# A change to a kernel

A Trainium2 kernel in raw Bass. Each change is traced through the code before it is run; then its result is given, and at the end why.

## The inputs

From the reference program:

~~~python
kernel_name = 'mk_adj_preln_d1_adj_256_972561'
_drawn_inputs = setup_inputs
def setup_inputs(seed: int = 0):
    np.random.seed(seed)
    _w = jnp.asarray
    def _rec_inputs():
        import jax
        import jax.numpy as jnp
        _gk = jax.random.key(seed)
        x = -0.0005207 + 1.001 * jax.random.normal(jax.random.fold_in(_gk, 1), (8192, 256), jnp.float32)
        _a = jax.random.bernoulli(jax.random.fold_in(_gk, 2), 0.000976562, (8192, 8192))
        adj = _a.astype(jnp.int32)
        return x, adj
    x, adj = _rec_inputs()
    def _L0_gnn_setup():
        import jax, jax.numpy as jnp
        import numpy as np
        MIN_NORM = 1e-15
        EPS = 1e-07
        MASK_FILL = -9000000000000000.0
        def logmap0(x, c):
            K = 1.0 / c
            sqrtK = K ** 0.5
            y = x[:, 1:]
            y_norm = jnp.clip(jnp.linalg.norm(y, axis=-1, keepdims=True), MIN_NORM)
            theta = jnp.clip(x[:, :1] / sqrtK, 1.0 + EPS)
            res = sqrtK * jnp.arccosh(theta) * y / y_norm
            return jnp.concatenate([jnp.zeros_like(x[:, :1]), res], axis=1)
        def proj(x, c):
            K = 1.0 / c
            y = x[:, 1:]
            x0 = jnp.sqrt(K + jnp.sum(y * y, axis=-1, keepdims=True))
            return jnp.concatenate([x0, y], axis=1)
        def expmap0(u, c):
            K = 1.0 / c
            sqrtK = K ** 0.5
            x = u[:, 1:]
            x_norm = jnp.clip(jnp.linalg.norm(x, axis=-1, keepdims=True), MIN_NORM)
            theta = x_norm / sqrtK
            res = jnp.concatenate([sqrtK * jnp.cosh(theta), sqrtK * jnp.sinh(theta) * x / x_norm], axis=1)
            return proj(res, c)
        key = jax.random.key(seed)
        k1, k2, k3, k4, k5 = jax.random.split(key, 5)
        N, D_in, D_out = (8192, 256, 256)
        x = jax.random.normal(k1, (N, D_in), dtype=jnp.float32)
        adj = jax.random.randint(k2, (N, N), 0, 2, dtype=jnp.int32)
        W_gcn = jax.random.normal(k3, (D_in - 1, D_out - 1), dtype=jnp.float32)
        std_w = 1.414 * (2.0 / (D_out + D_out)) ** 0.5
        W_att = jax.random.normal(k4, (D_out, D_out), dtype=jnp.float32) * std_w
        std_a = 1.414 * (2.0 / (2 * D_out + 1)) ** 0.5
        a_att = jax.random.normal(k5, (2 * D_out, 1), dtype=jnp.float32) * std_a
        return {'x': x, 'adj': adj, 'k': 1, 'W_gcn': W_gcn, 'W_att': W_att, 'a_att': a_att}
    _L0_gnn_all = _L0_gnn_setup()
    _L0_gnn_in = {k: v for k, v in _L0_gnn_all.items() if k in ('W_gcn', 'W_att', 'a_att', )}
    del _L0_gnn_all
    return {
        "x": x,
        "adj": adj,
        "L0_gnn_W_gcn": _L0_gnn_in["W_gcn"],
        "L0_gnn_W_att": _L0_gnn_in["W_att"],
        "L0_gnn_a_att": _L0_gnn_in["a_att"],
    }
def setup_inputs(seed=0):
    import zlib
    import numpy as np
    out = dict(_drawn_inputs(seed))
    spreads = {}
    factors = {}
    for name, (base, spread) in spreads.items():
        noise = np.random.default_rng([zlib.crc32(name.encode()), seed]).standard_normal(out[name].shape)
        drawn = base * np.exp(spread * noise) if base else spread * noise
        out[name] = jnp.asarray(drawn.astype(out[name].dtype))
    for name, factor in factors.items():
        out[name] = (out[name] * factor).astype(out[name].dtype)
    return out
~~~

## The kernel

This version passes the check below. Parts that the changes do not touch are left out, as marked.

~~~python
import math
from contextlib import ExitStack
import concourse.bass as bass
from concourse import mybir
ALU = mybir.AluOpType
ACT = mybir.ActivationFunctionType
AX = mybir.AxisListType
F32 = mybir.dt.float32
BF16 = mybir.dt.bfloat16
F16 = mybir.dt.float16
U32 = mybir.dt.uint32
I32 = mybir.dt.int32
P = 128
# ... lines 14 to 26 left out
def after(eng, sem, value):
    if not (isinstance(value, int) and value <= 0):
        eng.wait_ge(sem, value)
class Chain:
    def __init__(self, eng, sem, base):
        self.eng, self.sem, self.base, self.n = eng, sem, base, 0
    def __call__(self, ins):
        ins.then_inc(self.sem, 1)
        self.n += 1
        self.settle()
    def go(self, ins):
        ins.then_inc(self.sem, 1)
        self.n += 1
    def settle(self, but=0):
        self.eng.wait_ge(self.sem, self.base + self.n - but)
def gnn_kernel(nc, x, adj, w_gcn, w_att, a_att, out):
    N, D = x.shape
    DH = D // P
    NQ = N // QUAD
    TILES = N // P
    PAIRS = TILES // 2
    CHUNKS = 8
    CT = TILES // CHUNKS
    CP = CT // 2
    IB = 512
    BLOCKS = N // IB
    G32 = IB // B32
    QTR = 4
    QN = NQ // QTR
    UNITS = 2 * QTR
    UT = TILES // UNITS
    UM = UT // 2
    SLOTS = 2 * UT
    RT = IB // P
    with ExitStack() as ctx:
        def sb(name, shape, dt):
            return ctx.enter_context(nc.sbuf_tensor(name, shape, dt))
        def pb(name, shape, dt=F32):
            return ctx.enter_context(nc.psum_tensor(name, shape, dt))
        def sem(name):
            return ctx.enter_context(nc.semaphore(name))
        xz = sb("xz", [P, TILES * D], F32)
        xz_t = xz[:, :].rearrange("p (t d) -> p t d", d=D)
        LOADF = G32 * QN // 2
        NRAW = 2
        raw = [sb(f"raw{i}", [P, G32 * QN], BF16)[:, :] for i in range(NRAW)]
        raw += [xz[:, i * LOADF:(i + 1) * LOADF].bitcast(BF16) for i in range(QTR - NRAW)]
# ... lines 74 to 93 stand in the diff
        ones = sb("ones", [P, P], F32)
        diag = sb("diag", [P, DH, P], F32)
        hmean = sb("hmean", [P, D], F32)
        junk_v = sb("junk_v", [P, 2, D], F32)
        junk_a = sb("junk_a", [P, D], F32)
# ... lines 99 to 101 left out
        (rstd, nbias, q0, ny2, n2, c_, n_, a_, r_, w_, beta, gs, gr, tv, tmp64, tmp65) = [s64[:, i, :] for i in range(16)]
        sc = sb("sc", [P, 16], F32)
        e8 = sb("e8", [P, 16, 8], F32)
        h32 = gbuf[:, :].bitcast(F32).rearrange("p (t d) -> p t d", d=D)
        wide = ms[:, :, :].bitcast(F32)
# ... lines 107 to 117 stand in the diff
        x_loaded = [sem(f"x_loaded{c}") for c in range(CHUNKS)]
        prep_ready = sem("prep_ready")
        prep_multiplied = sem("prep_multiplied")
# ... lines 121 to 124 left out
        h_ready = sem("h_ready")
        h_transposed = sem("h_transposed")
        hT_copied = sem("hT_copied")
        z_multiplied = sem("z_multiplied")
        z_copied = sem("z_copied")
        z_squared = sem("z_squared")
        v_step = sem("v_step")
        r_ready = sem("r_ready")
        v_chunk = sem("v_chunk")
        v_norm = sem("v_norm")
        v_root = sem("v_root")
# ... lines 136 to 142 stand in the diff
        beta_ready = sem("beta_ready")
        w_ready = sem("w_ready")
        node_sum = sem("node_sum")
        split_high = sem("split_high")
        split_high_a = sem("split_high_a")
        split = sem("split")
        cf_ready = sem("cf_ready")
# ... lines 150 to 156 left out
        top_spread = sem("top_spread")
        logit_ready = sem("logit_ready")
        weight_ready = sem("weight_ready")
        adj_loaded = [sem(f"adj_loaded{i}") for i in range(QTR)]
        is_set = sem("is_set")
# ... lines 162 to 170 stand in the diff
        elu_squared = sem("elu_squared")
        ln_arg = sem("ln_arg")
# ... lines 173 to 180 left out
        x_nodes = x.rearrange("(a m w e) d -> a w m (e d)", a=QUAD, w=B32, e=2)
        x_rows = x.rearrange("(b k p) d -> b p k d", k=RT, p=P)
# ... lines 183 to 189 stand in the diff
            return sum(high_by_act(i) == by_act for i in range(t + 1))
        block = ctx.enter_context(nc.Block())
        @block.sync
        def _(sp):
# ... lines 194 to 200 left out
            def load_rows(j, b):
                sp.dma_start(xt[b][:, :, :], x_rows[j, :, :, :]).then_inc(xt_loaded[b], 16)
            def store_rows(j, b):
                sp.wait_ge(rows_ready, j + 1)
                sp.dma_start(out_rows[j, :, :, :], xt[b][:, :, :]).then_inc(stored[b], 16)
# ... lines 206 to 230 left out
        def _(pool):
# ... lines 232 to 245 left out
            with pool.If(is_wide == 0):
                for q in range(NRAW, QTR):
                    pool.wait_ge(split, (q - NRAW + 1) * (TILES // QTR))
                    load_adj(0, q)
                with pool.Fori(1, BLOCKS) as ib:
                    for q in range(QTR):
                        pool.wait_ge(transposed, ib * UNITS + (2 * (q + 1) - UNITS))
# ... lines 253 to 259 left out
        def _(act):
            def deviation(c):
                act.wait_ge(var_ready, c + 1)
# ... lines 263 to 295 stand in the diff
            act.dma_start(a2b[:, :], a_att[D:2 * D, :].rearrange("d o -> o d").to_broadcast([P, D])).then_inc(weights_loaded, 16)
            act.wait_ge(consts_set, 4)
            act.dma_start(wa[:, 0, 0:D], w_att[1:P + 1, :]).then_inc(weights_loaded, 16)
            act.dma_start(wa[0:P - 1, 1, 0:D], w_att[P + 1:D, :]).then_inc(weights_loaded, 16)
            act.dma_start(wg[1:P, 0, 0:D - 1], w_gcn[0:P - 1, :]).then_inc(weights_loaded, 16)
            act.dma_start(wg[:, 1, 0:D - 1], w_gcn[P - 1:D - 1, :]).then_inc(weights_loaded, 16)
            deviation(0)
            act.wait_ge(stats_ready, 1)
# ... lines 304 to 309 stand in the diff
            act.activation(ny2, ny2, ACT.Sqrt).then_inc(node_a, 1)
            act.wait_ge(node_v, 4)
            act.activation(n_, n2, ACT.Sqrt).then_inc(node_a, 1)
            act.wait_ge(node_v, 7)
            act.activation(w_, tv, ACT.Exp, bias=sc[:, 4:5]).then_inc(node_a, 1)
            def scale_unit(ib, u):
                n = ib * UNITS + u
                act.wait_ge(transposed, n + 1)
                if not (isinstance(ib, int) and ib == 0 and u < 2):
                    act.wait_ge(multiplied, (n - 1) * UT)
                mv = mT[u % 2][:, :, :, :].bitcast(BF16)
                for j in range(UT):
                    src = mv[:, j // 2, :, :].rearrange("p g (i e) -> p (g i) e", e=2)[:, :, j % 2]
                    act.activation(ms[:, (u % 2) * UT + j, :], src, ACT.Copy,
                                   scale=beta[:, u * UT + j:u * UT + j + 1]).then_inc(scaled, 1)
# ... lines 325 to 334 left out
            def square_rows(j, b, serial=False):
                for k in range(RT):
# ... lines 337 to 339 left out
                    act.activation(junk_a[:, 0:D - 1], hrow[:, k, 1:D], ACT.Square,
                                   accum_out=e8[:, 0, k:k + 1]).then_inc(elu_squared, 1)
# ... lines 342 to 355 left out
            def main(ib, b, prev, prev2, last=False):
                for u in range(UNITS):
                    if isinstance(ib, int) and ib == 0 and 1 <= u < UNITS - 1:
                        high_parts(range((u + 1) * UT, (u + 2) * UT))
                    scale_unit(ib, u)
                    if prev2 and u in late:
                        late[u](ib - 2, b)
                    if prev and u in (early_last if last else early):
                        (early_last if last else early)[u](ib - 1, 1 - b)
            act.wait_ge(flag_ready, 1)
            is_wide = act.value_load(wide_flag[0:1, 0:1])
            with act.If(is_wide == 0):
                act.wait_ge(beta_ready, 1)
                main(0, 0, False, False)
                main(1, 1, True, False)
                with act.Fori(0, BLOCKS // 2 - 2) as k:
                    for b in range(2):
                        main(2 * k + 2 + b, b, True, True)
# ... lines 374 to 382 stand in the diff
                with act.Fori(0, BLOCKS) as j:
                    for t in range(TILES):
                        act.wait_ge(logit_ready, j * TILES + (t + 1))
                        act.activation(weight[t % 2], weight[t % 2], ACT.Exp).then_inc(weight_ready, 1)
# ... lines 387 to 389 left out
                    tanh_rows(j, 0)
                    cosh_rows(j, 0)
# ... lines 392 to 401 stand in the diff
                for h in range(DH):
                    for e in range(2):
                        i = pe.transpose(hTp[k % 2][:, (h * 2 + e) * P:(h * 2 + e + 1) * P],
                                         hb[k % 2][:, e, h * P:(h + 1) * P], ident[:, :])
# ... lines 406 to 423 stand in the diff
            pe.wait_ge(node_v, 5)
# ... lines 425 to 525 stand in the diff
                for t in ts:
                    i = dve.bn_stats(st[:, t, :], xz_t[:, c * CT + t, :])
                own.go(i)
# ... lines 529 to 539 left out
            def variance_eps():
                own.settle()
                dve.tensor_scalar(ve, v, LN_EPS, None, ALU.add).then_inc(var_ready, 1)
# ... lines 543 to 551 left out
            def time_shift(c):
# ... lines 553 to 555 left out
                own.go(dve.tensor_tensor(q0[:, cols], q0[:, cols], nbias[:, cols], ALU.add))
            def time_clip(c):
                cols = slice(c * CT, (c + 1) * CT)
# ... lines 559 to 573 stand in the diff
                else:
                    step.settle()
                    dve.scalar_tensor_tensor(out=tmp64, in0=q0, scalar=1.0, in1=tmp65, op0=ALU.add, op1=ALU.mult)\
                       .then_inc(node_v, 1)
            def q_sum():
# ... lines 579 to 585 stand in the diff
                q = u // 2
# ... lines 587 to 590 left out
                if not (isinstance(ib, int) and ib == 0 and u < 2):
                    dve.wait_ge(scaled, (n - 1) * UT)
# ... lines 593 to 601 left out
            bias(0)
# ... lines 603 to 608 stand in the diff
            mean_square()
            variance()
            variance_eps()
            for c in range(CHUNKS):
                for k in range(CP):
                    n = c * CP + k
                    one = c < CHUNKS - 1
                    two = c < CHUNKS - 2
# ... lines 617 to 624 left out
                    if k == 1 and two:
# ... lines 626 to 632 stand in the diff
                        dve.wait_ge(q_ready, CHUNKS)
# ... lines 634 to 637 left out
                    if k == 0 and two:
                        statistics(c + 2, range(2, 4))
                    if k == 1 and two:
# ... lines 641 to 647 stand in the diff
                        q_square(1)
# ... lines 649 to 657 left out
            dve.wait_ge(z_squared, TILES)
            dve.tensor_scalar(n2, n2, NORM_FLOOR2, None, ALU.max).then_inc(node_v, 1)
# ... lines 660 to 664 left out
            step.go(dve.tensor_tensor(a_, c_, n_, ALU.mult))
            dve.wait_ge(node_v, 2)
            step.go(dve.reciprocal(tmp64, n_))
# ... lines 668 to 674 stand in the diff
            dve.tensor_reduce(sc[:, 2:3], a_, AX.X, ALU.max)
            step.settle()
            dve.tensor_scalar(sc[:, 1:2], sc[:, 1:2], -1.0, None, ALU.mult).then_inc(node_v, 1)
            dve.wait_ge(node_p, 1)
            step(dve.tensor_reduce(sc[0:3, 3:4], pm2[0:3, 0:P], AX.X, ALU.max))
# ... lines 680 to 686 stand in the diff
            dve.tensor_scalar(wide_flag[:, :], sc[:, 12:13], WIDE_T, None, ALU.is_gt).then_inc(flag_ready, 1)
            def split_tiles(ts):
# ... lines 689 to 692 left out
                for t in ts:
# ... lines 694 to 697 left out
                    dve.scalar_tensor_tensor(out=g[:, t, 1, :], in0=xz_t[:, t, :], scalar=gr[:, t:t + 1],
                                             in1=g[:, t, 0, :], op0=ALU.mult, op1=ALU.subtract).then_inc(split, 1)
            def root(own, dst, arg, half):
# ... lines 701 to 703 left out
                for _ in range(3):
# ... lines 705 to 742 stand in the diff
                    dve.scalar_tensor_tensor(out=hrow[:, k, :], in0=erow[b][:, k, :], scalar=-1.0, in1=hrow[:, k, :],
                                             op0=ALU.add, op1=ALU.add).then_inc(elu_ready, 1)
            def elu_norm(j):
# ... lines 746 to 750 left out
                dve.tensor_tensor(e8[:, 5, 0:RT], e8[:, 7, 0:RT], e8[:, 7, RT:2 * RT], ALU.add).then_inc(ln_arg, 1)
# ... lines 752 to 776 left out
            def finish(j, pair, b):
# ... lines 778 to 780 left out
                dve.wait_ge(xt_loaded[b], (pair + 1) * 16)
# ... lines 782 to 790 left out
                dve.scalar_tensor_tensor(out=xt[b][:, :, 0], in0=ch, scalar=0.5, in1=xt[b][:, :, 0],
                                         op0=ALU.mult, op1=ALU.add).then_inc(rows_ready, 1)
                assert own.n == N_FIN
            def mean_row():
# ... lines 795 to 816 stand in the diff
                        normalise(ib - 1, 1 - b, range(RT) if last else (0, 1))
                    if prev2 and u == 5:
                        sigmoid(ib - 2, b)
                    if prev and u == (5 if last else 7):
                        elu(ib - 1, 1 - b)
                    if prev and u == 6 and not last:
                        normalise(ib - 1, 1 - b, (2, 3))
                    if prev2 and u == (6 if last else 7):
                        finish(ib - 2, pair - 1, b)
                    if last and u == 6:
                        elu_norm(ib - 1)
                    if last and u == 7:
                        tanh_scale(ib - 1)
            dve.wait_ge(flag_ready, 1)
            is_wide = dve.value_load(wide_flag[0:1, 0:1])
            with dve.If(is_wide == 0):
# ... lines 833 to 841 left out
                def wide_block(j):
# ... lines 843 to 857 left out
                    for u in range(UNITS):
                        turn_wide(u)
                        for i in range(UT):
                            logits(u, i)
                            ins = dve.tensor_tensor(best, best, logit, ALU.max)
                            if u * UT + i < TILES - 1:
# ... lines 864 to 875 stand in the diff
                            t = u * UT + i
                            logits(u, i)
                            if t >= 2:
                                dve.wait_ge(multiplied, j * TILES + (t - 1))
# ... lines 880 to 886 stand in the diff
                    tanh_scale(j)
                    sigmoid(j, 0)
                    finish(j, j, 0)
                def column_reciprocals():
# ... lines 891 to 894 left out
                    dve.tensor_tensor(cf[:, :, 2], tmp65, cf[:, :, 1], ALU.subtract).then_inc(cf_ready, 1)
                for u in range(UNITS):
# ... lines 897 to 900 left out
                    else:
                        split_tiles(range(u * UT, u * UT + UM))
                    split_tiles(range(u * UT + UM, (u + 1) * UT))
# ... lines 904 to 909 stand in the diff
                        main(2 * k + 2 + b, k + 1, b, True, True)
                main(BLOCKS - 2, BLOCKS // 2 - 1, 0, True, True)
# ... lines 912 to 918 stand in the diff
                elu(j, 1)
# ... lines 920 to 923 left out
            with dve.Else():
# ... lines 925 to 927 left out
                dve.memset(hmean[:, :], 0.0).then_inc(v_wide_set, 1)
# ... lines 929 to 931 left out
                dve.wait_ge(v_wide_set, TILES + 1)
                dve.sem_inc(wide_free, 1)
# ... lines 934 to 951 left out
~~~

## The check

Each version is built for the chip and then run in the instruction-level simulator with its race detector on. The run must end, and the outputs must be finite and agree with the reference within bounds. A version can fail by a data race, a semaphore race, a deadlock, NaN or inf, wrong values, a read of memory that it has not written, or a refusal by the build. The simulator fills memory that was never written with NaN and refuses most reads of bytes that still belong to an earlier tile.

## Change 1, to the kernel above

~~~diff
--- before.py
+++ after.py
@@ -74,20 +74,20 @@
         rest = (QTR - NRAW) * LOADF
         def row_buffer(i):
             return xz[:, rest + i * RT * D:rest + (i + 1) * RT * D]
-        uT = row_buffer(0).rearrange("p (h i) -> p h i", h=DH)
-        hrow, *erow = [row_buffer(i).rearrange("p (k d) -> p k d", d=D) for i in (1, 2, 3)]
-        xt = [row_buffer(i).rearrange("p (k d) -> p k d", d=D) for i in (4, 5)]
+        hrow, *erow = [row_buffer(i).rearrange("p (k d) -> p k d", d=D) for i in (0, 1, 2)]
+        xt = [row_buffer(i).rearrange("p (k d) -> p k d", d=D) for i in (3, 4)]
         gbuf = sb("gbuf", [P, TILES * 2 * D], F16)
         g = gbuf[:, :].rearrange("p (t s d) -> p t s d", s=2, d=D)
         ring = gbuf[:, 0:4 * 4 * D * 2].bitcast(F32)
         hb = [ring[:, i * 2 * D:(i + 1) * 2 * D].rearrange("p (e d) -> p e d", e=2) for i in range(2)]
         hT = [ring[:, (2 + i) * 2 * D:(3 + i) * 2 * D].rearrange("p (h e j) -> p h e j", h=DH, e=2) for i in range(2)]
-        prep = gbuf[:, 4 * 4 * D * 2:4 * 4 * D * 2 + 4 * D].bitcast(F32)
-        a2b, ub = prep[:, 0:D], prep[:, D:2 * D]
+        prep = gbuf[:, 4 * 4 * D * 2:4 * 4 * D * 2 + 10 * D].bitcast(F32)
+        a2b = prep[:, 0:D]
+        wa = prep[:, D:3 * D].rearrange("p (h d) -> p h d", h=DH)
+        wgT = prep[:, 3 * D:5 * D].rearrange("p (h d) -> p h d", h=DH)
         mT = [sb(f"mT{i}", [P, UM, G32, B32], U32) for i in range(2)]
         ms = sb("ms", [P, SLOTS, IB], BF16)
-        wg = sb("wg", [P, DH, D], F32)
-        wa = sb("wa", [P, DH, D + 1], F32)
+        wg = sb("wg", [P, DH, 2 * D - 1], F32)
         wide_flag = sb("wide_flag", [P, 1], I32)
         cf = sb("cf", [P, TILES, 3], BF16)
         ident = sb("ident", [P, P], F32)
@@ -107,11 +107,11 @@
         fill, logit, best, top_row = [wide[:, 2 * i:2 * i + 2, :].rearrange("p a b -> p (a b)") for i in range(4)]
         weight = [wide[:, 2 * i:2 * i + 2, :].rearrange("p a b -> p (a b)") for i in (4, 5)]
         diag_top = wide[:, 12:14, :].rearrange("p a b -> p (a b)")
-        acc = [[pb(f"acc{b}{h}", [P, IB]) for h in range(DH)] for b in range(2)]
-        hp = [pb(f"hp{i}", [P, 512]) for i in range(RT)]
-        pm, pm2 = hp[3], hp[2]
-        hTp = [acc[0][i] for i in range(2)]
-        zp = [acc[1][i] for i in range(2)]
+        acc = [[pb(f"acc{b}{k}", [P, 2 * D]) for k in range(RT)] for b in range(2)]
+        pm, pm2 = acc[1][2], acc[1][3]
+        hTp = acc[0][0:2]
+        zp = [acc[0][2:4], acc[1][0:2]]
+        wide_turn, wide_top = acc[1][0:2]
         consts_set = sem("consts_set")
         ident_cleared = sem("ident_cleared")
         weights_loaded = sem("weights_loaded")
@@ -136,7 +136,7 @@
         v_scale = sem("v_scale")
         v_sig = sem("v_sig")
         v_fin = sem("v_fin")
-        a_step = sem("a_step")
+        h_squared = sem("h_squared")
         node_v = sem("node_v")
         node_a = sem("node_a")
         node_p = sem("node_p")
@@ -162,9 +162,7 @@
         transposed = sem("transposed")
         scaled = sem("scaled")
         multiplied = sem("multiplied")
-        acc_copied = sem("acc_copied")
-        projected = sem("projected")
-        hp_read = sem("hp_read")
+        acc_read = sem("acc_read")
         neg_ready = sem("neg_ready")
         exp_ready = sem("exp_ready")
         elu_ready = sem("elu_ready")
@@ -183,7 +181,7 @@
         out_rows = out.rearrange("(b k p) d -> b p k d", k=RT, p=P)
         adj_v = adj.rearrange("(b g i) (a n) -> b a i g n", g=G32, i=B32, a=QUAD)
         VCH = 10
-        N_NORM, N_ROOT, N_SCALE, N_SIG, N_FIN = 12, 12, 2, 2 * 4 + 11, 4
+        N_NORM, N_NORM_WIDE, N_ROOT, N_SCALE, N_SIG, N_FIN = 18, 14, 12, 2, 2 * 4 + 11, 4
         def high_by_act(t):
             return t >= 2 * UT and t % UM >= UM // 2
         def highs(t, by_act):
@@ -263,33 +261,34 @@
                 act.activation(c16[:, 5, :], c16[:, 4, :], ACT.Sqrt).then_inc(sd_ready, 1)
             def h_tiles(n, k):
                 after(act, h_transposed, n - 1)
-                after(act, a_step, 2 * (n - 1))
+                after(act, h_squared, 2 * (n - 1))
                 for e in range(2):
                     t = 2 * n + e
                     act.activation(hb[k % 2][:, e, :], xz_t[:, t, :], ACT.Relu,
                                    bias=nbias[:, t:t + 1], scale=rstd[:, t:t + 1]).then_inc(h_ready, 1)
-            def h_square(n, k):
-                act.wait_ge(h_ready, 2 * n + 2)
+            def z_square(n):
                 for t in (2 * n, 2 * n + 1):
-                    after(act, a_step, t)
-                    act.activation(junk_a[:, 0:D - 1], hb[k % 2][:, t % 2, 1:D], ACT.Square,
-                                   accum_out=ny2[:, t:t + 1]).then_inc(a_step, 1)
+                    act.wait_ge(z_multiplied, t + 1)
+                    after(act, z_squared, t)
+                    act.activation(junk_a[:, 0:D - 1], zp[n % 2][t % 2][:, 0:D - 1], ACT.Square,
+                                   accum_out=n2[:, t:t + 1]).then_inc(z_squared, 1)
             def hT_copy(n, k):
                 act.wait_ge(h_transposed, n + 1)
-                after(act, z_multiplied, n - 1)
+                after(act, z_multiplied, 2 * (n - 1))
                 act.activation(hT[k % 2], hTp[k % 2][:, :].rearrange("p (h e j) -> p h e j", h=DH, e=2),
                                ACT.Copy).then_inc(hT_copied, 1)
             def node_chunk(c, last=False):
                 for k in range(CP):
                     n = c * CP + k
+                    hT_copy(n, k)
                     if k == CP - 1 and not last:
                         act.wait_ge(stats_ready, c + 2)
                     if not (last and k == CP - 1):
                         h_tiles(n + 1, k + 1)
-                    h_square(n, k)
+                    if n > 0:
+                        z_square(n - 1)
                     if k == 1 and not last:
                         deviation(c + 1)
-                    hT_copy(n, k)
                     if k == 0 and last:
                         act.wait_ge(node_v, 1)
                         act.activation(tmp64, tmp64, ACT.Sqrt).then_inc(node_a, 1)
@@ -304,6 +303,7 @@
             h_tiles(0, 0)
             for c in range(CHUNKS):
                 node_chunk(c, last=(c == CHUNKS - 1))
+            z_square(PAIRS - 1)
             act.wait_ge(node_v, 2)
             act.activation(c_, c_, ACT.Ln).then_inc(node_a, 1)
             act.wait_ge(node_v, 3)
@@ -374,9 +374,6 @@
                 main(BLOCKS - 2, 0, True, True)
                 main(BLOCKS - 1, 1, True, True, last=True)
                 cosh_rows(BLOCKS - 2, 0)
-                act.wait_ge(multiplied, BLOCKS * TILES)
-                act.wait_ge(projected, (BLOCKS - 1) * RT)
-                act.activation(uT[:, DH - 1, :], acc[1][DH - 1][:, :], ACT.Copy).then_inc(acc_copied, 1)
                 for f in (*early.values(), *late.values()):
                     f(BLOCKS - 1, 1)
             with act.Else():
@@ -392,10 +389,20 @@
         @block.tensor
         def _(pe):
             pe.wait_ge(consts_set, 4)
-            pe.wait_ge(prep_ready, 1)
-            for h in range(DH):
-                pe.matmul(pm[:, h * P:(h + 1) * P], ones[:, :], diag[:, h, :], start=True, stop=True)\
-                  .then_inc(prep_multiplied, 1)
+            def turn_weights():
+                pe.wait_ge(weights_loaded, 16 * 5)
+                for m in range(DH):
+                    for h in range(DH):
+                        i = pe.transpose(pm[:, m * D + h * P:m * D + (h + 1) * P], wg[:, h, m * P:(m + 1) * P],
+                                         ident[:, :])
+                i.then_inc(prep_multiplied, 1)
+            def join_weights():
+                pe.wait_ge(prep_ready, 1)
+                for h in range(DH):
+                    for m in range(DH):
+                        i = pe.matmul(pm2[:, h * D:(h + 1) * D], wgT[:, m, h * P:(h + 1) * P], wa[:, m, :],
+                                      start=(m == 0), stop=(m == DH - 1))
+                i.then_inc(prep_multiplied, 1)
             def turn(n, k):
                 pe.wait_ge(h_ready, 2 * n + 2)
                 after(pe, hT_copied, n - 1)
@@ -406,18 +413,21 @@
                 i.then_inc(h_transposed, 1)
             def mult(n, k):
                 pe.wait_ge(hT_copied, n + 1)
-                after(pe, z_copied, n - 1)
+                after(pe, z_copied, 2 * (n - 1))
+                after(pe, z_squared, 2 * (n - 1))
                 for e in range(2):
                     for h in range(DH):
-                        i = pe.matmul(zp[k % 2][:, e * D:(e + 1) * D], hT[k % 2][:, h, e, :], wg[:, h, :],
+                        i = pe.matmul(zp[k % 2][e][:, 0:2 * D - 1], hT[k % 2][:, h, e, :], wg[:, h, :],
                                       start=(h == 0), stop=(h == DH - 1))
-                i.then_inc(z_multiplied, 1)
+                    i.then_inc(z_multiplied, 1)
             def node_chunk(c, last=False):
                 for k in range(CP):
                     if not (last and k == CP - 1):
                         turn(c * CP + k + 1, k + 1)
                     mult(c * CP + k, k)
             turn(0, 0)
+            turn_weights()
+            join_weights()
             pe.wait_ge(prep_ready, 2)
             for c in range(CHUNKS):
                 node_chunk(c, last=(c == CHUNKS - 1))
@@ -425,101 +435,85 @@
             pe.transpose(pm2[0:3, 0:P], sc[:, 0:3], ident[:, :]).then_inc(node_p, 1)
             pe.wait_ge(node_v, 6)
             pe.matmul(pm2[:, P:P + 3], ones[0:3, :], sc[0:3, 5:8], start=True, stop=True).then_inc(node_p, 1)
+            def node_sums(u):
+                if u == 0:
+                    pe.wait_ge(cf_ready, 1)
+                pe.wait_ge(split, (u + 1) * UT)
+                for t in range(u * UT, (u + 1) * UT):
+                    for h in range(DH):
+                        for part in range(2):
+                            i = pe.matmul((pm, pm2)[h][:, 0:3], g[:, t, part, h * P:(h + 1) * P], cf[:, t, :],
+                                          start=(t == 0 and part == 0), stop=(t == TILES - 1 and part == 1))
+                i.then_inc(node_sum, 1)
+            def spread_mean():
+                pe.wait_ge(node_v, 8)
+                for h in range(DH):
+                    i = pe.matmul(pm[:, D + h * P:D + (h + 1) * P], ones[:, :], diag[:, h, :], start=True, stop=True)
+                i.then_inc(node_p, 1)
             def multiply(ib, b, u, first):
                 for j in range(UT):
                     t = u * UT + j
                     if first:
                         pe.wait_ge(split, t + 1)
+                        if u == UNITS - 1 and j == UM:
+                            node_sums(u)
+                        if u == UNITS - 1 and j == UT - 1:
+                            spread_mean()
                     pe.wait_ge(scaled, ib * TILES + (t + 1))
-                    for h in range(DH):
-                        for part in range(2):
-                            i = pe.matmul(acc[b][h][:, :], g[:, t, part, h * P:(h + 1) * P], ms[:, t % SLOTS, :],
-                                          start=(t == 0 and part == 0), stop=(t == TILES - 1 and part == 1))
+                    for k in range(RT):
+                        i = pe.matmul(acc[b][k][:, :], ms[:, t % SLOTS, k * P:(k + 1) * P],
+                                      g[:, t, :, :].rearrange("p s d -> p (s d)"),
+                                      start=(t == 0), stop=(t == TILES - 1))
                     i.then_inc(multiplied, 1)
-                if first:
-                    if u == 0:
-                        pe.wait_ge(cf_ready, 1)
-                    for t in range(u * UT, (u + 1) * UT):
-                        for h in range(DH):
-                            for part in range(2):
-                                i = pe.matmul((pm, pm2)[h][:, 0:3], g[:, t, part, h * P:(h + 1) * P], cf[:, t, :],
-                                              start=(t == 0 and part == 0), stop=(t == TILES - 1 and part == 1))
-                    i.then_inc(node_sum, 1)
-            def project(j, ks, serial=False):
-                pe.wait_ge(acc_copied, (j + 1) * DH)
-                for k in ks:
-                    if isinstance(j, int) and j == 0:
-                        if k == 3:
-                            pe.wait_ge(node_v, 9)
-                    elif not serial:
-                        pe.wait_ge(hp_read, (j - 1) * RT + (k + 1))
-                    for h in range(DH):
-                        i = pe.matmul(hp[k][:, 0:D + 1], uT[:, h, k * P:(k + 1) * P], wa[:, h, :],
-                                      start=(h == 0), stop=(h == DH - 1))
-                    i.then_inc(projected, 1)
-            def main(ib, b, prev, last=False):
+                if first and u < UNITS - 1:
+                    node_sums(u)
+            def main(ib, b):
                 for u in range(UNITS):
+                    if u == 0 and isinstance(ib, int) and ib == 1:
+                        pe.wait_ge(node_v, 9)
                     if u == 0 and not (isinstance(ib, int) and ib < 2):
-                        pe.wait_ge(acc_copied, (ib - 1) * DH)
+                        pe.wait_ge(acc_read, (ib - 1) * RT)
                     multiply(ib, b, u, isinstance(ib, int) and ib == 0)
-                    if prev and u == 1:
-                        if isinstance(ib, int) and ib == 1:
-                            pe.wait_ge(node_v, 8)
-                            for h in range(DH):
-                                i = pe.matmul(pm[:, D:2 * D], diag[:, h, :], wa[:, h, 0:D],
-                                              start=(h == 0), stop=(h == DH - 1))
-                            i.then_inc(node_p, 1)
-                        project(ib - 1, range(RT) if last else (0, 1))
-                    if prev and u == 4 and not last:
-                        project(ib - 1, (2, 3))
             pe.wait_ge(flag_ready, 1)
             is_wide = pe.value_load(wide_flag[0:1, 0:1])
             with pe.If(is_wide == 0):
-                main(0, 0, False)
-                main(1, 1, True)
-                with pe.Fori(0, BLOCKS // 2 - 2) as k:
+                main(0, 0)
+                main(1, 1)
+                with pe.Fori(0, BLOCKS // 2 - 1) as k:
                     for b in range(2):
-                        main(2 * k + 2 + b, b, True)
-                main(BLOCKS - 2, 0, True)
-                main(BLOCKS - 1, 1, True, last=True)
-                project(BLOCKS - 1, range(RT))
+                        main(2 * k + 2 + b, b)
             with pe.Else():
                 with pe.Fori(0, BLOCKS) as j:
                     pe.wait_ge(best_ready, j + 1)
                     for k in range(RT):
-                        i = pe.transpose(hp[0][:, k * P:(k + 1) * P], best[:, k * P:(k + 1) * P], ident[:, :])
+                        i = pe.transpose(wide_turn[:, k * P:(k + 1) * P], best[:, k * P:(k + 1) * P], ident[:, :])
                     i.then_inc(best_turned, 1)
                     pe.wait_ge(top_ready, j + 1)
-                    pe.matmul(hp[1][:, :], ones[:, :], diag_top, start=True, stop=True).then_inc(top_spread, 1)
+                    pe.matmul(wide_top[:, :], ones[:, :], diag_top, start=True, stop=True).then_inc(top_spread, 1)
                     for t in range(TILES):
                         pe.wait_ge(weight_ready, j * TILES + (t + 1))
-                        for h in range(DH):
-                            i = pe.matmul(acc[0][h][:, :], h32[:, t, h * P:(h + 1) * P], weight[t % 2],
+                        for k in range(RT):
+                            i = pe.matmul(acc[0][k][:, 0:D], weight[t % 2][:, k * P:(k + 1) * P], h32[:, t, :],
                                           start=(t == 0), stop=(t == TILES - 1))
                         i.then_inc(multiplied, 1)
-                    project(j, range(RT), serial=True)
         @block.vector
         def _(dve):
             step = Chain(dve, v_step, 0)
             dve.memset(wg[:, :, :], 0.0).then_inc(consts_set, 1)
-            step(dve.memset(wa[:, :, :], 0.0))
-            dve.wait_ge(consts_set, 3)
-            dve.tensor_copy(wa[:, 1, D:D + 1], ident[:, P - 1:P]).then_inc(consts_set, 1)
+            dve.memset(wa[:, :, :], 0.0).then_inc(consts_set, 1)
             def fold_weights():
                 dve.wait_ge(weights_loaded, 16 * 5)
                 for h in range(DH):
-                    step(dve.scalar_tensor_tensor(out=junk_v[:, h, :], in0=wa[:, h, 0:D], scalar=1.0, in1=a2b[:, :],
-                                                  op0=ALU.mult, op1=ALU.mult, accum_out=sc[:, 8 + h:9 + h]))
-                dve.wait_ge(consts_set, 4)
-                dve.tensor_scalar(diag[:, 0, :], ident[:, :], sc[:, 8:9], None, ALU.mult)
-                dve.tensor_scalar(diag[:, 1, :], ident[:, :], sc[:, 9:10], None, ALU.mult).then_inc(prep_ready, 1)
-                dve.wait_ge(prep_multiplied, DH)
-                step(dve.tensor_copy(ub[:, :], pm[:, 0:D]))
-                for h in range(DH):
-                    step(dve.scalar_tensor_tensor(out=junk_v[:, h, 0:D - 1], in0=wg[:, h, 0:D - 1], scalar=1.0,
-                                                  in1=ub[:, 0:D - 1], op0=ALU.mult, op1=ALU.mult,
-                                                  accum_out=wg[:, h, D - 1:D]))
-                dve.sem_inc(prep_ready, 1)
+                    step.go(dve.scalar_tensor_tensor(out=junk_v[:, h, :], in0=wa[:, h, 0:D], scalar=1.0,
+                                                     in1=a2b[:, :], op0=ALU.mult, op1=ALU.mult,
+                                                     accum_out=sc[:, 8 + h:9 + h]))
+                step.settle()
+                step(dve.tensor_copy(wa[:, :, 0], sc[:, 8:10]))
+                dve.wait_ge(prep_multiplied, 1)
+                dve.tensor_copy(wgT[:, :, :], pm[:, :].rearrange("p (m d) -> p m d", m=DH)).then_inc(prep_ready, 1)
+                dve.wait_ge(prep_multiplied, 2)
+                dve.tensor_copy(wg[:, :, D - 1:2 * D - 1], pm2[:, :].rearrange("p (h d) -> p h d", h=DH))\
+                   .then_inc(prep_ready, 1)
             s, d, cv, v, ve, sd = [c16[:, i, :] for i in range(6)]
             own = Chain(dve, v_chunk, 0)
             def statistics(c, ts):
@@ -559,15 +553,16 @@
                 own.settle()
                 dve.tensor_scalar(q0[:, cols], q0[:, cols], THETA_MIN, None, ALU.max).then_inc(q_ready, 1)
             def z_copy(n, k):
-                dve.wait_ge(z_multiplied, n + 1)
-                dve.tensor_scalar(xz_t[:, 2 * n:2 * n + 2, :], zp[k % 2][:, :].rearrange("p (t d) -> p t d", d=D),
-                                  1.0, None, ALU.mult).then_inc(z_copied, 1)
-            def z_square(t):
-                dve.wait_ge(z_copied, t // 2 + 1)
-                after(dve, z_squared, t - 1)
-                dve.scalar_tensor_tensor(out=junk_v[:, t % 2, 0:D - 1], in0=xz_t[:, t, 0:D - 1], scalar=1.0,
-                                         in1=xz_t[:, t, 0:D - 1], op0=ALU.mult, op1=ALU.mult,
-                                         accum_out=n2[:, t:t + 1]).then_inc(z_squared, 1)
+                for e in range(2):
+                    dve.wait_ge(z_multiplied, 2 * n + e + 1)
+                    dve.tensor_scalar(xz_t[:, 2 * n + e, :], zp[k % 2][e][:, D - 1:2 * D - 1],
+                                      1.0, None, ALU.mult).then_inc(z_copied, 1)
+            def h_square(t):
+                h = hb[t // 2 % 2][:, t % 2, 1:D]
+                dve.wait_ge(h_ready, t + 1)
+                after(dve, h_squared, t - 1)
+                dve.scalar_tensor_tensor(out=junk_v[:, t % 2, 0:D - 1], in0=h, scalar=1.0, in1=h,
+                                         op0=ALU.mult, op1=ALU.mult, accum_out=ny2[:, t:t + 1]).then_inc(h_squared, 1)
             def q_square(part):
                 if part == 0:
                     step.go(dve.tensor_scalar(tmp65, q0, 1.0, None, ALU.subtract))
@@ -579,7 +574,7 @@
                 dve.wait_ge(node_a, 1)
                 dve.tensor_tensor(c_, q0, tmp64, ALU.add).then_inc(node_v, 1)
             def y_floor():
-                dve.wait_ge(a_step, TILES)
+                dve.wait_ge(h_squared, TILES)
                 dve.tensor_scalar(ny2, ny2, NORM_FLOOR2, None, ALU.max).then_inc(node_v, 1)
             def turn_unit(ib, u):
                 n = ib * UNITS + u
@@ -603,6 +598,8 @@
             time_shift(0)
             time_clip(0)
             fold_weights()
+            h_square(0)
+            h_square(1)
             dve.wait_ge(x_loaded[1], 16 * QUAD)
             statistics(1, range(CT))
             mean_parts()
@@ -626,7 +623,8 @@
                         statistics(c + 2, range(4, 6))
                     if k == 2 and two:
                         mean_parts()
-                    z_square(2 * n)
+                    if n + 1 < PAIRS:
+                        h_square(2 * (n + 1))
                     if k == 0 and one:
                         bias(c + 1)
                     if k == 2 and c == CHUNKS - 2:
@@ -641,7 +639,8 @@
                         statistics(c + 2, range(6, CT))
                     if k == 2 and two:
                         mean_square()
-                    z_square(2 * n + 1)
+                    if n + 1 < PAIRS:
+                        h_square(2 * (n + 1) + 1)
                     if k == 0 and one:
                         time_shift(c + 1)
                     if k == 2 and c == CHUNKS - 2:
@@ -668,7 +667,7 @@
             step.settle(1)
             step(dve.tensor_scalar(a_, a_, ACOSH_MIN, None, ALU.max))
             step(dve.tensor_tensor(r_, a_, tmp64, ALU.mult))
-            dve.tensor_tensor(tv, r_, xz_t[:, :, D - 1], ALU.mult).then_inc(r_ready, 1)
+            dve.tensor_tensor(tv, r_, xz_t[:, :, 0], ALU.mult).then_inc(r_ready, 1)
             dve.wait_ge(r_ready, 1)
             step.go(dve.tensor_reduce(sc[:, 1:2], tv, AX.X, ALU.min))
             dve.tensor_reduce(sc[:, 0:1], tv, AX.X, ALU.max)
@@ -680,7 +679,7 @@
             dve.tensor_scalar(sc[0:3, 5:8], ident[0:3, 0:3], sc[0:3, 3:4], None, ALU.mult).then_inc(node_v, 1)
             dve.wait_ge(node_p, 2)
             dve.tensor_scalar(sc[:, 4:5], pm2[:, P:P + 1], -1.0, None, ALU.mult).then_inc(node_v, 1)
-            step(dve.reciprocal(xz_t[:, :, D - 1], r_))
+            step(dve.reciprocal(xz_t[:, :, 0], r_))
             step(dve.tensor_reduce(sc[:, 12:13], pm2[:, P:P + 2], AX.X, ALU.add))
             step(dve.scalar_tensor_tensor(out=sc[:, 12:13], in0=pm2[:, P + 2:P + 3], scalar=WIDE_T / WIDE_NORM,
                                           in1=sc[:, 12:13], op0=ALU.mult, op1=ALU.max))
@@ -705,38 +704,46 @@
                     own(dve.reciprocal(rec, dst))
                     own(dve.tensor_tensor(rec, rec, half, ALU.mult))
                     own(dve.scalar_tensor_tensor(out=dst, in0=dst, scalar=0.5, in1=rec, op0=ALU.mult, op1=ALU.add))
-            def copy_acc(j, b, serial=False, halved=False):
+            def normalise(j, b, ks, serial=False):
                 dve.wait_ge(multiplied, (j + 1) * TILES)
-                if not serial:
-                    after(dve, projected, j * RT)
-                for h in range(DH - 1 if halved else DH):
-                    dve.tensor_copy(uT[:, h, :], acc[b][h][:, :]).then_inc(acc_copied, 1)
-            def normalise(j, b, ks, serial=False):
                 for pair in range(ks[0], ks[-1], 2):
-                    own = Chain(dve, v_norm, j * N_NORM + N_NORM // 4 * pair)
+                    n_norm = N_NORM_WIDE if serial else N_NORM
+                    own = Chain(dve, v_norm, j * n_norm + n_norm // 4 * pair)
                     two = (pair, pair + 1)
                     empty, den, rden = [e8[:, i, pair:pair + 2] for i in (1, 2, 3)]
                     for i, k in enumerate(two):
-                        dve.wait_ge(projected, j * RT + (k + 1))
-                        own.go(dve.tensor_scalar(empty[:, i:i + 1], hp[k][:, D:D + 1], 0.0, None, ALU.is_equal))
-                    for i, k in enumerate(two):
-                        own.settle()
-                        ins = dve.tensor_tensor(den[:, i:i + 1], hp[k][:, D:D + 1], empty[:, i:i + 1], ALU.add)
-                    own(ins)
+                        if serial:
+                            own.go(dve.tensor_copy(den[:, i:i + 1], acc[b][k][:, 0:1]))
+                        else:
+                            halves = acc[b][k][:, :].rearrange("p (s d) -> p d s", s=2)[:, 0:1, :]
+                            own.go(dve.tensor_reduce(den[:, i:i + 1], halves, AX.X, ALU.add))
+                    own.settle()
+                    own(dve.tensor_scalar(empty, den, 0.0, None, ALU.is_equal))
+                    own(dve.tensor_tensor(den, den, empty, ALU.add))
                     own(dve.reciprocal(rden, den))
                     if not serial:
                         after(dve, tanh_ready, j * RT)
                     for i, k in enumerate(two):
-                        dve.scalar_tensor_tensor(out=hrow[:, k, :], in0=hmean[:, :], scalar=empty[:, i:i + 1],
-                                                 in1=hp[k][:, 0:D], op0=ALU.mult, op1=ALU.add).then_inc(hp_read, 1)
+                        rest = acc[b][k][:, 0:D] if serial else acc[b][k][:, D:2 * D]
+                        ins = dve.scalar_tensor_tensor(out=hrow[:, k, :], in0=hmean[:, :], scalar=empty[:, i:i + 1],
+                                                       in1=rest, op0=ALU.mult, op1=ALU.add)
+                        if serial:
+                            ins.then_inc(acc_read, 1)
+                        else:
+                            own.go(ins)
+                    if not serial:
+                        for i, k in enumerate(two):
+                            own.settle(0 if i else 1)
+                            dve.tensor_tensor(hrow[:, k, :], acc[b][k][:, 0:D], hrow[:, k, :], ALU.add)\
+                               .then_inc(acc_read, 1)
                     for i, k in enumerate(two):
-                        dve.wait_ge(hp_read, j * RT + (k + 1))
+                        dve.wait_ge(acc_read, j * RT + (k + 1))
                         dve.tensor_scalar(erow[b][:, k, :], hrow[:, k, :], rden[:, i:i + 1], 0.0, ALU.mult, ALU.min)\
                            .then_inc(neg_ready, 1)
                         own.go(dve.tensor_scalar(hrow[:, k, :], hrow[:, k, :], rden[:, i:i + 1], 0.0,
                                                  ALU.mult, ALU.max))
                     own.settle()
-                    assert own.n == N_NORM // 2
+                    assert own.n == n_norm // 2
             def elu(j, b):
                 for k in range(RT):
                     dve.wait_ge(exp_ready, j * RT + (k + 1))
@@ -795,22 +802,17 @@
                 dve.wait_ge(node_sum, UNITS)
                 step(dve.tensor_reduce(sc[:, 10:11], pm[:, 0:3], AX.X, ALU.add))
                 step(dve.tensor_reduce(sc[:, 11:12], pm2[:, 0:3], AX.X, ALU.add))
-                dve.tensor_scalar(diag[:, 0, :], ones[:, :], sc[:, 10:11], 1.0 / N, ALU.mult, ALU.mult)
-                dve.tensor_scalar(diag[:, 1, :], ones[:, :], sc[:, 11:12], 1.0 / N, ALU.mult, ALU.mult)\
+                dve.tensor_scalar(diag[:, 0, :], ident[:, :], sc[:, 10:11], 1.0 / N, ALU.mult, ALU.mult)
+                dve.tensor_scalar(diag[:, 1, :], ident[:, :], sc[:, 11:12], 1.0 / N, ALU.mult, ALU.mult)\
                    .then_inc(node_v, 1)
+                dve.wait_ge(node_p, 3)
+                dve.tensor_copy(hmean[:, :], pm[:, D:2 * D]).then_inc(node_v, 1)
+                dve.wait_ge(node_v, 9)
             def main(ib, pair, b, prev, prev2, last=False):
                 for u in range(UNITS):
                     turn_unit(ib, u)
-                    if isinstance(ib, int) and ib == 1 and u == 3:
-                        mean_row()
-                    if isinstance(ib, int) and ib == 1 and u == 4:
-                        dve.wait_ge(node_p, 3)
-                        dve.tensor_copy(hmean[:, :], pm[:, D:2 * D]).then_inc(node_v, 1)
-                        dve.wait_ge(node_v, 9)
                     if prev2 and u == 1:
                         elu_norm(ib - 2)
-                    if prev and u == 3:
-                        copy_acc(ib - 1, 1 - b)
                     if prev2 and u == 3:
                         tanh_scale(ib - 2)
                     if prev and u == 4:
@@ -864,12 +866,12 @@
                                 own(ins)
                     ins.then_inc(best_ready, 1)
                     dve.wait_ge(best_turned, j + 1)
-                    own(dve.tensor_reduce(sc[:, 12:16], hp[0][:, :].rearrange("p (k n) -> p k n", k=RT), AX.X, ALU.max))
+                    own(dve.tensor_reduce(sc[:, 12:16], wide_turn[:, :].rearrange("p (k n) -> p k n", k=RT), AX.X, ALU.max))
                     for k in range(RT):
                         ins = dve.tensor_scalar(diag_top[:, k * P:(k + 1) * P], ident[:, :], sc[:, 12 + k:13 + k], None, ALU.mult)
                     ins.then_inc(top_ready, 1)
                     dve.wait_ge(top_spread, j + 1)
-                    own(dve.tensor_copy(top_row, hp[1][:, :]))
+                    own(dve.tensor_copy(top_row, wide_top[:, :]))
                     for u in range(UNITS):
                         turn_wide(u)
                         for i in range(UT):
@@ -880,7 +882,6 @@
                             dve.tensor_tensor(weight[t % 2], logit, top_row, ALU.subtract).then_inc(logit_ready, 1)
                     dve.sem_inc(wide_free, 1)
                     assert own.n == N_WIDE
-                    copy_acc(j, 0, serial=True)
                     normalise(j, 0, range(RT), serial=True)
                     elu(j, 0)
                     elu_norm(j)
@@ -904,6 +905,7 @@
                     if u >= 2:
                         turn_unit(0, u)
                 dve.wait_ge(split, TILES)
+                mean_row()
                 main(1, 0, 1, True, False)
                 with dve.Fori(0, BLOCKS // 2 - 2) as k:
                     for b in range(2):
@@ -912,7 +914,6 @@
                 main(BLOCKS - 1, BLOCKS // 2 - 1, 1, True, True, last=True)
                 j = BLOCKS - 2
                 sigmoid(j, 0)
-                copy_acc(j + 1, 1, halved=True)
                 finish(j, j // 2, 0)
                 j = BLOCKS - 1
                 normalise(j, 1, range(RT))
~~~

### Trace

Step 1, the hunks in order.
- Buffers: `uT` goes and `hrow`, `erow`, `xt` shift down one row buffer of `xz`. `prep` grows to 10*D F16 elements of `gbuf`, holding `a2b`, `wa`, `wgT`. `wg` widens to 2D-1 = 511 columns.
- PSUM: `acc` becomes 2x4 full banks. `pm`, `pm2` are acc[1][2], acc[1][3]; `hTp` is acc[0][0:2]; `zp` is acc[0][2:4] and acc[1][0:2].
- Semaphores: `h_squared` replaces `a_step`; `acc_read` replaces `acc_copied`, `projected`, `hp_read`. N_NORM goes 12 to 18, and N_NORM_WIDE = 14 is new.
- ACT: `z_square` reads PSUM, `hT_copy` moves first in the pair, and the final uT copy goes.
- PE: adds `turn_weights`, `join_weights`, `node_sums`, `spread_mean`; the main product now has ms stationary and g moving; `project` goes.
- DVE: new `fold_weights`, per-tile `z_copy`, `h_square`; column 0 replaces column D-1; `normalise` reads acc directly; `mean_row` moves before `main(1, ...)`; wide-path names change.

Step 2, space and set-up. `prep` is 2560 F16 = 1280 F32 = 5*256, exactly a2b (256), wa (512) and wgT (512). It starts at F16 element 8192; hb and hT end at F32 2048, which is F16 4096. No overlap. Eight PSUM tensors of 2 KiB take the eight banks. `consts_set` still receives two increments from DVE (wg and wa memsets), in place of wg and the tensor_copy, so the waits for 4 keep their meaning.

Step 3, weight folding. Can `join_weights` read an unfinished `wa` or `wgT`? The two dot products are followed by `step.settle()`, then `step(dve.tensor_copy(wa[:, :, 0], sc[:, 8:10]))` completes before the wgT copy, which raises `prep_ready` to 1. PE waits for that. `turn_weights` waits `weights_loaded` 80, and its last transpose raises `prep_multiplied` to 1; join raises it to 2 before DVE rewrites wg. Column 255 of wg is the memset zero at transpose time, and wa[127,1,:] is zero, so the unused 256th row contributes nothing. `pe.wait_ge(prep_ready, 2)` precedes `mult`. The output of 511 fp32 columns is 2044 bytes, within one bank.

Step 4, pair pipeline counts. `z_multiplied` is raised per tile, twice a pair. For n = 2, `mult` waits z_copied 2 and z_squared 2, both meaning pair 0. For n = 31 it waits 60, pairs 0 to 29, and zp[1] was last used by pair 29. `hT_copy` waits 2*(n-1), consistent. `h_tiles(2)` waits h_squared 2, that is pair 0. DVE issues h_square(0) and (1) after `fold_weights`, then the next pair's inside the loop, up to tile 63. Counts agree.

Step 5, same bank, two readers. ACT runs `act.wait_ge(z_multiplied, t + 1)` and reads `zp[n % 2][t % 2][:, 0:D - 1]`. DVE runs `dve.wait_ge(z_multiplied, 2 * n + e + 1)` and reads `zp[k % 2][e][:, D - 1:2 * D - 1]`. For tile 0 both read acc[0][2] on all partitions after the same value 1. Does anything keep them apart? ACT's other wait is on its own z_squared, and DVE's copy has no z_squared wait in the printed lines. The Trainium skill's PSUM page says a VectorE read and a ScalarE read of one bank and quadrant at once collide, even on disjoint columns. Whether the simulator's detector flags two readers is not stated. This stands as a possible bank conflict.

Step 6, mean row. node_sums(0..6) follow their units; node_sums(7) is issued at j == 4 of unit 7, after products that need only units DVE has already turned for block 0. DVE then meets node_sum 8, writes diag and raises node_v to 8. PE at j == 7 takes it, writes pm[:, D:2D] and raises node_p to 3; DVE copies hmean and raises node_v to 9. PE waits 9 before writing acc[1]. No cycle. DVE has read pm[:,0:3] before the start flag clears that bank's bits, and that group is already finished.

Step 7, main product. Stationary ms is [128,128] bf16 and moving g[:, t] is 512 F16, one bank each, with one group per bank from t == 0. `acc_read` rises 4 per block; PE for ib = 2 waits 4, which DVE supplies in main(1) at u 4 and 6. For ib = 15 it waits 56, blocks 0 to 13. tanh_ready for normalise(ib-1) concerns blocks up to ib-2, whose scale DVE issued at u = 3. The ACT placement dictionaries are left out, but no printed wait closes a loop.

Step 8, the chain counts in `normalise`, non-serial. Per pair: two tensor_reduce, empty, den add, reciprocal, two `own.go(ins)`, two positive-part ops. That is 9, matching `assert own.n == n_norm // 2` with 18. The base is `j * n_norm + n_norm // 4 * pair`. For pair 0 it is j*18. For pair 2 it is 18 // 4 * 2 = 4 * 2 = 8, while nine increments have gone before. Formerly 12 // 4 * 2 = 6, equal to half of 12. The new base is one short, and the assert does not look at it.

Step 9, following that in block 0, pair 2. v_norm is 9 on entry. The two tensor_reduce writes to `den` will make it 10 and 11. `own.settle()` waits for 8 + 2 = 10, met when only the first has finished. The next op, `own(dve.tensor_scalar(empty, den, 0.0, ...))`, reads both columns of den, so the second reduce's column is read with nothing ordering it. Its own wait is for 11, met by that second reduce rather than by itself, so the add reads `empty` unordered; the reciprocal reads den likewise. Then `own.settle(0 if i else 1)` is one short too, so hrow[:, k, :] is read while the mean op may still be writing it. Does queue order save it? The skill's Vector engine page says the drain does not make a same-engine read-after-write safe without a semaphore. Pair 2 runs at u == 6 of main(1) and in every later block.

Step 10, the remaining places. Moving the weight column to 0 is consistent across `tv`, `reciprocal(xz_t[:, :, 0], r_)` and den; the squares of `hrow` and `erow` use 1:D, and the output's column 0 comes from `ch`. The wide path has the same slip, 14 // 4 * 2 = 6 against 7.

Step 11, weighing. Values would probably be right if instructions finished in order, and no deadlock appears. The off-by-one base leaves read-after-write pairs on den, empty and hrow unordered in every block, on any schedule, for the race detector to find. The shared zp bank between ACT and DVE is an earlier but less certain conflict of the same class. The forecast is a data race.

Verdict before the run: it fails with a data race (chance of passing: 5 in 100).

### Result

The version failed with a data race.

~~~text
PsumBankConflict: PSUM bank conflict (core 0): Activation READ(acc02) and the earlier DVE READ(acc02) both use PSUM bank 2, partitions 0-31, and nothing orders them: the earlier instruction is DVE instruction #43 and engine Activation is only synchronized with DVE instructions through #28.
Prior Instruction I-4811 : DVE TensorScalarPtr wait:S[z_multiplied]>=1 out=[dt.float32@xz_set:[[16384, 128], [1, 256]]] in=[dt.float32@acc02_set+255:[[512, 128], [1, 256]], 1] op0=AluOpType.mult reverse0=False op1=AluOpType.bypass reverse1=False apply_transpose=False is_tensor_scalar_addr=False is_scalar_tensor_tensor=False is_tensor_tensor_scan=False negate_second_output=False  update:S[z_copied]++1
Current Instruction I-421 : ACT Activation wait:S[z_multiplied]>=1 out=[dt.float32@junk_a_set:[[256, 128], [1, 255]], dt.float32@s64_set+256:[[1024, 128], [1, 1]]] in=[dt.float32@acc02_set:[[512, 128], [1, 255]], 0, 1, 0] func=ActivationFunctionType.Square  update:S[z_squared]++1
~~~

## Trying a fix

Step 5 found this: the message's bank 2 is `acc02`, tile 0's `zp`, read by DVE `z_copy` and ACT `z_square` after the same `z_multiplied` 1. ACT must wait for `z_copied` too. Steps 8 to 10 found the short `v_norm` base, also mended, for 18 and 14.

~~~diff
--- before.py
+++ after.py
@@ -270,4 +270,5 @@
                 for t in (2 * n, 2 * n + 1):
                     act.wait_ge(z_multiplied, t + 1)
+                    act.wait_ge(z_copied, t + 1)
                     after(act, z_squared, t)
                     act.activation(junk_a[:, 0:D - 1], zp[n % 2][t % 2][:, 0:D - 1], ACT.Square,
@@ -709,5 +710,5 @@
                 for pair in range(ks[0], ks[-1], 2):
                     n_norm = N_NORM_WIDE if serial else N_NORM
-                    own = Chain(dve, v_norm, j * n_norm + n_norm // 4 * pair)
+                    own = Chain(dve, v_norm, j * n_norm + n_norm * pair // 4)
                     two = (pair, pair + 1)
                     empty, den, rden = [e8[:, i, pair:pair + 2] for i in (1, 2, 3)]
~~~

`z_copied` reaches t + 1 only when the copy of tile t is done, so the two reads of each bank become ordered. The new edge should close no cycle: the old `z_square` waits show that `z_copy(n, k)` comes before `bias(c + 1)`, and ACT squares pair n one pair later. The second base becomes 9, or 7 when serial, matching the asserts. The left-out waits and the regrouped main product could still hide another fault, but a pass is likely. Chance of passing: 82 in 100.

The patched version passed the check.

The run confirms that the patch orders the reads of `zp`; it was not run on a chip. It cures the fault, and makes ACT's square of a tile wait for DVE's copy of that tile. Making `z_copy` wait for `z_squared` instead would also order the two reads; that version was not run, and part of DVE's loop is left out. The kept `z_multiplied` wait adds no order, since `z_copied` t + 1 already follows it. The `v_norm` hunk was not run alone, so it is not proven.

## Why change 1 failed

The deciding rule comes from the message and from the Trainium skill's PSUM page: two engines may not use one bank and quadrant unordered, even when both read and the columns are disjoint.

In the kernel before the change only DVE read `zp`. Its square read the copied `xz_t` and waited for `z_copied`.

A chip could be harmed too. The PSUM page measured ScalarE-read against VectorE-read: status 1004 and mostly wrong data where the accesses overlap, and here one increment releases both.

The trace in hindsight. Step 5 decided it: it found the reported pair, the shared value 1 and the missing order. It left open whether two readers are flagged; the message settles that they are.

Step 11 weighs this wrongly in "an earlier but less certain conflict": no wait orders the two reads on any schedule, and it is the fault the check reported.

Steps 8 and 9 recount correctly. The first run stopped before that point, so no run showed this second fault. The patched version does not have it, since `n_norm * pair // 4` gives 9 for pair 2, and 7 in the wide path.

Step 7 left the ACT dictionaries, which are not printed, open; the patched version's pass shows no deadlock there.

To carry over. When a change gives a PSUM tile a second reader on another engine, check that something other than the producer's semaphore orders the two readers, because on trn2 two engines that read one bank and quadrant at the same time collide even at disjoint columns. When a chain's per-call count changes, recompute each base that comes from integer division, here 18 // 4 * 2 against 9.
